# A change to a kernel

A Trainium2 kernel in Tile for eight cores. Each change is traced through the code before it is run; then its result is given, and at the end why.

## The inputs

From the reference program:

~~~python
kernel_name = 'mk_conv_preact_d1_conv_nchw8_9882b9'
_drawn_inputs = setup_float32
def setup_float32(seed: int = 0):
    np.random.seed(seed)
    _w = jnp.asarray
    def _rec_inputs():
        import jax
        import jax.numpy as jnp
        _gk = jax.random.key(0)
        x = -0.000125 + 0.9999 * jax.random.normal(jax.random.fold_in(_gk, 1), (32, 8, 256, 512), jnp.float32)
        return x
    x = _rec_inputs()
    def _L0_conv_setup():
        import jax, jax.numpy as jnp
        import numpy as np
        T, B, N, D = (32, 8, 256, 512)
        TAU = 2.0
        VTH = 1.0
        ALPHA = 4.0
        def _spike(v):
            s = jax.nn.sigmoid(ALPHA * v)
            return s + jax.lax.stop_gradient((v > 0).astype(v.dtype) - s)
        key = jax.random.key(0)
        k0, k1, k2 = jax.random.split(key, 3)
        scale = 1.0 / np.sqrt(D)
        return {'x': jax.random.normal(k0, (T, B, N, D), jnp.float32), 'tr_mx': jnp.zeros((B, N, D), jnp.float32), 'W_lif': jax.random.normal(k1, (D, D), jnp.float32) * scale, 'b_lif': jnp.zeros((D,), jnp.float32), 'W_rec': jax.random.normal(k2, (D, D), jnp.float32) * scale, 'b_rec': jnp.zeros((D,), jnp.float32)}
    _L0_conv_all = _L0_conv_setup()
    _L0_conv_in = {k: v for k, v in _L0_conv_all.items() if k in ('tr_mx', 'W_lif', 'b_lif', 'W_rec', 'b_rec', )}
    del _L0_conv_all
    return {
        "x": x,
        "L0_conv_tr_mx": _L0_conv_in["tr_mx"],
        "L0_conv_W_lif": _L0_conv_in["W_lif"],
        "L0_conv_b_lif": _L0_conv_in["b_lif"],
        "L0_conv_W_rec": _L0_conv_in["W_rec"],
        "L0_conv_b_rec": _L0_conv_in["b_rec"],
    }
def setup_float32(seed=0):
    import zlib
    import numpy as np
    out = dict(_drawn_inputs(seed))
    spreads = {'L0_conv_tr_mx': (0.0, 0.587), 'L0_conv_b_lif': (0.0, 0.1), 'L0_conv_b_rec': (0.0, 0.1)}
    factors = {}
    for name, (base, spread) in spreads.items():
        noise = np.random.default_rng([zlib.crc32(name.encode()), seed]).standard_normal(out[name].shape)
        drawn = base * np.exp(spread * noise) if base else spread * noise
        out[name] = jnp.asarray(drawn.astype(out[name].dtype))
    for name, factor in factors.items():
        out[name] = (out[name] * factor).astype(out[name].dtype)
    return out
def setup_inputs():
    return {k: jnp.asarray(v).astype(jnp.bfloat16) for k, v in setup_float32(0).items()}
~~~

## The kernel

This version passes the check below.

~~~python
import ml_dtypes
import numpy as np
from concourse import bass, mybir
from concourse.libnrt import (
    PhysicalAddress,
    get_dma_mask_from_physical,
    logical_to_physical_core_id,
)
A = mybir.AluOpType
AF = mybir.ActivationFunctionType
ET = mybir.EngineType
BF = mybir.dt.bfloat16
F32 = mybir.dt.float32
T, B, N, D = 32, 8, 256, 512
NARM = 256
RING = 5
EARLY = 12
CHUNK = 2
BATCHES = [1, 1] + [2] * 15
LOCAL = 6
POW = 2
OUTSTANDING = 2
LEAD = 7
XT = 18
def input_shard_spec():
    return {
        "x": (None, ("core_a", "core_b"), None, None),
        "L0_conv_tr_mx": (("core_a", "core_b", "hbm"), None, None),
    }
def _consts():
    c = np.zeros((128, 40), np.float32)
    c[:, 0:32] = 2.0 ** np.arange(32)[None, :]
    c[:, 32] = 1.0
    c[65, 33] = -1.0
    return c
def _constb():
    c = np.zeros((128, 384), np.float32)
    c[:, 0:128] = np.eye(128)
    c[:, [128 + 64, 128 + 65, 128 + 96]] = -1.0
    c[:, [256 + 0, 256 + 32]] = 1.0
    return c.astype(ml_dtypes.bfloat16)
def _sel():
    s = np.zeros((8, 8, 128), np.float32)
    for r in range(8):
        s[r, 2 * (r // 2) : 2 * (r // 2) + 2, :] = 1.0 / (2 * N * D)
    return s.reshape(64, 128)
def kernel(tc, ins, outs):
    nc = tc.nc
    x, out = ins["x"], outs[0]
    consts = nc.inline_tensor(_consts(), name="gn_consts")
    constb = nc.inline_tensor(_constb(), name="gn_constb")
    seld = nc.inline_tensor(_sel(), name="gn_sel")
    batch_of, starts = {}, []
    t0 = 0
    for j, n in enumerate(BATCHES):
        starts.append(t0)
        for t in range(t0, t0 + n):
            batch_of[t] = j
        t0 += n
    with (
        tc.tile_pool(name="const", bufs=1) as cp,
        tc.tile_pool(name="work", bufs=2) as wp,
        tc.tile_pool(name="pst", bufs=1, space=bass.MemoryType.PSUM) as pst,
        tc.tile_pool(name="ps1", bufs=2, space=bass.MemoryType.PSUM) as ps1,
        tc.tile_pool(name="ps2", bufs=2, space=bass.MemoryType.PSUM) as ps2,
        tc.tile_pool(name="pss", bufs=1, space=bass.MemoryType.PSUM) as pss,
    ):
        ring = [cp.tile([128, 8, 2 * D], BF, name=f"ring{i}") for i in range(RING)]
        recvs = {j: cp.tile([8, 2 * n], F32, name=f"recv{j}") for j, n in enumerate(BATCHES) if starts[j] >= LOCAL}
        xs, xo = {}, {}
        cst = cp.tile([128, 40], F32, name="cst")
        onesn = cp.tile([128, 128], F32, name="onesn")
        half = cp.tile([128, 32], F32, name="half")
        cbf = cp.tile([128, 384], BF, name="cbf")
        sel = cp.tile([8, 128], F32, name="sel")
        wlh = [cp.tile([128, 2, D], BF, name=f"wl{k}") for k in range(2)]
        wl = [wlh[k // 2][:, k % 2, :] for k in range(4)]
        ones1 = cp.tile([128, 1], BF, name="ones1")
        both0 = cp.tile([128, 2, 2 * D], BF, name="both0")
        wr = cp.tile([128, 4, D], BF, name="wr")
        bl = cp.tile([1, D], BF, name="bl")
        br = cp.tile([128, 2, D], BF, name="br")
        lst = cp.tile([128, D], BF, name="lst")
        warm = cp.tile([128, 128], BF, name="warm")
        ident = cbf[:, 0:128]
        mem = cp.tile([128, 2 * D], BF, name="mem", tag="xx", bufs=XT)
        for t in range(T):
            if t < EARLY:
                xs[t] = cp.tile([128, 2 * D], BF, name=f"x{t}", tag="xx", bufs=XT)
            else:
                xs[t] = cp.tile([128, 2 * D], BF, name=f"x{t}")
        chunks = [list(range(t, min(T, t + CHUNK))) for t in range(EARLY, T, CHUNK)]
        def load_x(t):
            src = x[t, bass.ds(own, 1)].rearrange("o (p q) d -> p (o q d)", q=2)
            nc.sync.dma_start(out=xs[t][:], in_=src)
        def load_other(t):
            src = x[t, bass.ds(1 - own, 1)].rearrange("o (p q) d -> p (o q d)", q=2)
            xo[t] = wp.tile([128, 2 * D], BF, name=f"xo{t}", tag="xo", bufs=4)
            nc.sync.dma_start(out=xo[t][:], in_=src)
        with (
            tc.collective(
                replica_groups=[list(range(8))],
                shared_outs=[r[:] for r in ring] + [r[:] for r in recvs.values()] + [xs[t][:] for t in range(EARLY, T)],
                sems=len(recvs) + 2 * RING + 2 + len(chunks),
            ) as cc,
            tc.manual_schedule(),
        ):
            sems = list(cc.sems)
            st_sems = {j: sems.pop() for j in recvs}
            arr_sems = [sems.pop() for _ in range(RING)]
            credits = [sems.pop() for _ in range(RING)]
            fed = [sems.pop() for _ in chunks]
            told = sems.pop()
            arr_half = sems.pop()
            parts = {}
            negm, rstd, rs2, R = {}, {}, {}, {}
            def part(j, o=""):
                if (j, o) not in parts:
                    parts[j, o] = cp.tile([128, 2 * BATCHES[j]], F32, name=f"part{o}{j}")
                return parts[j, o]
            def add_up(t, src, o="", on_dve=False):
                j = batch_of[t]
                i = t - starts[j]
                p = part(j, o)[:, i : i + 1]
                if on_dve:
                    jd = wp.tile([128, 2 * D], BF, name="jd", bufs=1)
                    nc.vector.tensor_scalar(jd[:], src[:], 1.0, 0.0, op0=A.mult, op1=A.add, accum_out=p)
                else:
                    ja = wp.tile([128, 2 * D], BF, name="ja", bufs=1)
                    nc.scalar.activation(ja[:], src[:], AF.Identity, accum_out=p)
            summed = {}
            def sum_both(j):
                n = BATCHES[j]
                sums = pss.tile([128, n], F32, name="sums", tag="st")
                todo = [(i, src[starts[j] + i], c) for i in range(n) for src in (xs, xo) for c in range(8)]
                for k, (i, src, c) in enumerate(todo):
                    nc.tensor.matmul(
                        sums[:, i : i + 1],
                        src[:, c * 128 : (c + 1) * 128],
                        ones1[:],
                        start=(k == 0),
                        stop=(k == len(todo) - 1),
                    )
                summed[j] = sums
            def sum_keep(j):
                nc.vector.tensor_copy(part(j)[:, 0 : BATCHES[j]], summed.pop(j)[:])
            def square_up(t, src, o=""):
                j = batch_of[t]
                n, i = BATCHES[j], t - starts[j]
                ja = wp.tile([128, 2 * D], BF, name="ja", bufs=1)
                nc.scalar.activation(ja[:], src[:], AF.Square, accum_out=part(j, o)[:, n + i : n + i + 1])
            def stats_send(j):
                n = BATCHES[j]
                loc = pss.tile([1, 2 * n], F32, name="loc", tag="st")
                nc.tensor.matmul(loc[:], cst[:, 32:33], part(j)[:], start=True, stop=True)
                mine = cp.tile([1, 2 * n], F32, name=f"mine{j}")
                nc.scalar.copy(mine[:], loc[:])
                inc = cc.remote_dma_broadcast_einops(
                    recvs[j][:], mine[:], remote_sem=st_sems[j], repeat="R p f -> S (R p) f"
                )
                cc.wait_inc(st_sems[j], inc, acquire=[recvs[j][:]])
            def stats_finish(j):
                n, s0 = BATCHES[j], starts[j]
                tot = pss.tile([128, 2 * n], F32, name="tot", tag="st")
                if s0 < LOCAL:
                    nc.tensor.matmul(tot[:], onesn[:], part(j)[:], start=True, stop=False)
                    nc.tensor.matmul(tot[:], onesn[:], part(j, "o")[:], start=False, stop=True)
                else:
                    nc.tensor.matmul(tot[:], sel[:], recvs[j][:], start=True, stop=True)
                ms = cp.tile([128, 2 * n], F32, name=f"ms{j}")
                m, e2 = ms[:, 0:n], ms[:, n : 2 * n]
                nm = cp.tile([128, n], F32, name=f"nm{j}")
                ve = cp.tile([128, n], F32, name=f"ve{j}")
                rd = cp.tile([128, n], F32, name=f"rd{j}")
                r2 = cp.tile([128, n], F32, name=f"r2{j}")
                sd = cp.tile([128, n], F32, name=f"sd{j}")
                rr = cp.tile([128, n], BF, name=f"rr{j}")
                for i in range(n):
                    t = s0 + i
                    negm[t] = nm[:, i : i + 1]
                    rstd[t] = rd[:, i : i + 1]
                    rs2[t] = r2[:, i : i + 1]
                    R[t] = rr[:, i : i + 1]
                nc.vector.tensor_copy(ms[:], tot[:])
                yield
                nc.vector.scalar_tensor_tensor(ve[:], m, -1.0, m, op0=A.mult, op1=A.mult)
                nc.vector.tensor_scalar(nm[:], m, -1.0, None, op0=A.mult)
                yield
                nc.vector.tensor_tensor(ve[:], ve[:], e2, op=A.add)
                nc.vector.tensor_copy(rr[64:128, :], ms[64:128, 0:n])
                yield
                nc.vector.tensor_scalar(ve[:], ve[:], 0.0, 1e-5, op0=A.max, op1=A.add)
                nc.vector.tensor_tensor(rr[96:128, :], ms[96:128, 0:n], rr[96:128, :], op=A.subtract)
                if s0 < POW:
                    nc.gpsimd.tensor_tensor(rd[:], ve[:], half[:, 0:n], op=A.pow)
                    yield
                    nc.vector.tensor_tensor(rr[0:64, :], ve[0:64, :], rd[0:64, :], op=A.mult)
                    nc.vector.tensor_tensor(sd[:], ve[:], rd[:], op=A.mult)
                    nc.vector.tensor_tensor(r2[:], rd[:], cst[:, s0 : s0 + n], op=A.mult)
                else:
                    nc.scalar.activation(sd[:], ve[:], AF.Sqrt)
                    yield
                    nc.vector.tensor_copy(rr[0:64, :], sd[0:64, :])
                    nc.vector.reciprocal(rd[:], sd[:])
                    yield
                    nc.vector.tensor_tensor(r2[:], rd[:], cst[:, s0 : s0 + n], op=A.mult)
                nc.vector.tensor_tensor(rr[32:64, :], sd[32:64, :], rr[32:64, :], op=A.subtract)
            pending = []
            def small(k=1):
                for _ in range(k):
                    while pending:
                        try:
                            next(pending[0])
                            break
                        except StopIteration:
                            pending.pop(0)
            half_a, half_b = range(2), range(2, 4)
            xT, xm, p1, g = {}, {}, {}, {}
            state = {}
            def transposed(block):
                pt = pst.tile([128, 4, 256], BF, name="pt")
                for k in range(4):
                    for q in range(2):
                        a = q * D + k * 128
                        nc.tensor.transpose(pt[:, k, q * 128 : (q + 1) * 128], block(slice(a, a + 128)), ident)
                return pt
            def first(t):
                if t == 0:
                    pt = transposed(lambda c: both0[:, bass.ds(own_pe, 1), c].rearrange("p o f -> p (o f)"))
                else:
                    pt = transposed(lambda c: xs[t][:, c])
                xT[t] = cp.tile([128, 4, 256], BF, name=f"xT{t}", tag="xx", bufs=XT)
                i = t - starts[batch_of[t]]
                total = part(batch_of[t])[:, i : i + 1]
                if t == 0:
                    nc.vector.tensor_copy(xT[t][:], pt[:])
                elif t < LOCAL:
                    nc.scalar.activation(xT[t][:], pt[:], AF.Copy)
                else:
                    nc.scalar.activation(xT[t][:], pt[:], AF.Identity, accum_out=total)
            def center(t):
                xm[t] = wp.tile([128, 4, 256], BF, name="xm")
                if t == 0:
                    nc.gpsimd.tensor_scalar(xm[t][:], xT[t][:], negm[t], None, op0=A.add)
                    return
                nc.scalar.activation(xm[t][:], xT[t][:], AF.Identity, bias=negm[t])
            def shifted(t):
                src = xs[t][:]
                if t == 0:
                    src = both0[:, bass.ds(own_pool, 1), :].rearrange("p o f -> p (o f)")
                nc.gpsimd.tensor_tensor(xs[t][:], src, br[:].rearrange("p q d -> p (q d)"), op=A.add)
            def product_raw(t, part=range(4), ks=range(4)):
                if t not in p1:
                    p1[t] = ps1.tile([128, 4, 256], F32, name="p1")
                for e in part:
                    for k in ks:
                        nc.tensor.matmul(
                            p1[t][:, e, :],
                            wl[k][:, e * 128 : (e + 1) * 128],
                            xT[t][:, k, :],
                            start=(k == 0 and e % 2 == 0),
                            stop=False,
                        )
            def product_bias(t):
                for e in range(4):
                    nc.tensor.matmul(
                        p1[t][:, e, :],
                        lst[:, e * 128 : (e + 1) * 128],
                        R[t].broadcast_to([128, 256]),
                        start=False,
                        stop=(e % 2 == 1),
                    )
            def charge(t):
                Y = wp.tile([128, 4, 256], F32, name="Y", bufs=1)
                nc.vector.scalar_tensor_tensor(Y[:], p1[t][:], rs2[t], state["u"][:], op0=A.mult, op1=A.add)
                state["Y"] = Y
            def gate(t):
                g[t] = wp.tile([128, 4, 256], BF, name="g")
                nc.vector.scalar_tensor_tensor(
                    g[t][:], state["Y"][:], float(2.0 ** (t + 1)), xm[t][:], op0=A.is_le, op1=A.mult
                )
            def reset(t):
                u = wp.tile([128, 4, 256], F32, name="u", bufs=1)
                nc.vector.scalar_tensor_tensor(
                    u[:], state["Y"][:], float(2.0 ** (t + 1)), state["Y"][:], op0=A.is_le, op1=A.mult
                )
                state["u"] = u
            p2s = {}
            def second(t, halves=range(2)):
                for q in halves:
                    p2 = ps2.tile([128, D], F32, name="p2")
                    for k in range(4):
                        nc.tensor.matmul(
                            p2[:], g[t][:, k, q * 128 : (q + 1) * 128], wr[:, k, :], start=(k == 0), stop=(k == 3)
                        )
                    p2s[t, q] = p2
            def final(t, q):
                nc.vector.scalar_tensor_tensor(
                    ring[t % RING][:, 0, q * D : (q + 1) * D],
                    p2s.pop((t, q))[:],
                    rstd[t],
                    xs[t][:, q * D : (q + 1) * D],
                    op0=A.mult,
                    op1=A.add,
                )
            def phys(lg, r, par):
                return PhysicalAddress.from_phys(logical_to_physical_core_id(lg - lg % 8 + r, par, trn_type="TRN2"))
            def engines_for(me, peers):
                masks = {i: get_dma_mask_from_physical(me.phys, peers[i].phys) for i in range(1, 8)}
                engs = {}
                for i in sorted(masks, key=lambda i: bin(masks[i]).count("1")):
                    engs[i] = next(e for e in range(16) if masks[i] >> e & 1 and e not in engs.values())
                return engs
            feeds = {c + 4: c for c in range(len(chunks))}
            def ship(t, half=None):
                s, nxt = t % RING, (t + 1) % RING
                slot = ring[s][:] if half is None else ring[s][:, :, half * D : (half + 1) * D]
                arrived = arr_half if half == 0 else arr_sems[s]
                for arm in tc.SwitchCoreId([ET.Pool], n=NARM):
                    lg, par = arm.logical, arm.node_id_4 & 1
                    r = lg % 8
                    peers = [phys(lg, i, par) for i in range(8)]
                    c = feeds.get(t)
                    if c is not None and r == 1:
                        mask = get_dma_mask_from_physical(arm.pa.phys, peers[0].phys)
                        for i in chunks[c]:
                            cc.remote_dma(
                                xs[i][:],
                                xo[i][:],
                                remote_sem=fed[c],
                                pid=peers[0].pnc,
                                routing_id=peers[0].rid,
                                dma_engine_mask=mask,
                            )
                    if c is not None and r == 0:
                        mask = get_dma_mask_from_physical(peers[1].phys, arm.pa.phys)
                        cc.wait_inc(
                            fed[c], len(chunks[c]) * bin(mask).count("1"), acquire=[xs[i][:] for i in chunks[c]]
                        )
                    if r != 0:
                        mask = get_dma_mask_from_physical(arm.pa.phys, peers[0].phys)
                        if t >= RING:
                            cc.wait_inc(credits[s], 1, block_collective=True)
                        cc.remote_dma(
                            slot[:, r, :],
                            slot[:, 0, :],
                            remote_sem=arrived,
                            pid=peers[0].pnc,
                            routing_id=peers[0].rid,
                            dma_engine_mask=mask,
                        )
                    else:
                        if half == 0:
                            cc.wait_entry_barrier(synchronizes=[ring[s][:]])
                        if RING <= t + 1 < T:
                            engs = engines_for(arm.pa, peers)
                            cc.remote_sem_update(
                                credits[nxt],
                                pid=peers[1].pnc,
                                routing_id=peers[1].rid,
                                dma_engine_mask=1 << engs[1],
                                release=[ring[nxt][:]],
                                local_sem=told,
                            )
                            cc.remote_dma_fused(
                                [
                                    bass.RemoteDMATransfer(
                                        dma_engine_mask=1 << engs[i],
                                        srcs=[],
                                        dsts=[
                                            bass.Dst(None, rid=peers[i].rid, pnc=peers[i].pnc, write_sem=credits[nxt].sem)
                                        ],
                                        alu_op=bass.HOSTGEN_ALU_COPY,
                                    )
                                    for i in range(2, 8)
                                ],
                                local_sem=told,
                            )
                        if t == T - 1:
                            cc.wait_inc(told, 7 * (T - RING), block_collective=True)
                        tot = sum(bin(get_dma_mask_from_physical(p.phys, peers[0].phys)).count("1") for p in peers[1:])
                        cc.wait_inc(arrived, tot, acquire=[slot])
            pieces = []
            def store(t, half=None):
                slot = ring[t % RING][:]
                dst = out[t].rearrange("b (p q) d -> p b (q d)", q=2)
                with tc.If(pid == 0):
                    for i in range(2 if half is None else 1):
                        if half is None:
                            part = (slice(None), slice(4 * i, 4 * i + 4), slice(None))
                        else:
                            part = (slice(None), slice(None), slice(half * D, half * D + D))
                        if len(pieces) >= OUTSTANDING:
                            nc.sync.keepalive_nop([nc.sync.lower_ap(pieces[-OUTSTANDING])])
                        nc.sync.dma_start(out=dst[part], in_=slot[part])
                        pieces.append(dst[part])
            wld = ins["L0_conv_W_lif"][:, :].rearrange("(h k p) e -> h p k e", p=128, k=2)
            nc.scalar.dma_start(out=cbf[:], in_=constb[:, :])
            for i in range(2):
                nc.sync.dma_start(out=both0[:, i, :], in_=x[0, i].rearrange("(p q) d -> p (q d)", q=2))
            nc.scalar.dma_start(out=wlh[0][:], in_=wld[0])
            nc.sync.dma_start(out=wlh[1][:], in_=wld[1])
            nc.scalar.dma_start(out=mem[:], in_=ins["L0_conv_tr_mx"][0].rearrange("(p q) d -> p (q d)", q=2))
            nc.gpsimd.dma_start(out=cst[:], in_=consts[:, :])
            nc.gpsimd.dma_start(out=bl[:], in_=ins["L0_conv_b_lif"][:].rearrange("(o d) -> o d", o=1))
            pid = nc.sync.partition_id()
            own = pid % 2
            own_pe = nc.tensor.partition_id() % 2
            own_pool = nc.gpsimd.partition_id() % 2
            nc.vector.memset(warm[:], 0.0)
            nc.vector.memset(onesn[:], 1.0 / (2 * N * D))
            nc.vector.memset(half[:], -0.5)
            nc.vector.memset(ones1[:], 1.0)
            for j in range(1, len(BATCHES) - len(recvs)):
                nc.vector.memset(part(j, "o")[:, 0 : BATCHES[j]], 0.0)
            wact = cp.tile([128, 8], F32, name="wact")
            nc.vector.memset(wact[:], 0.0)
            nc.scalar.activation(wact[:], wact[:], AF.Sqrt)
            load_x(1)
            load_other(1)
            nc.sync.dma_start(out=wr[:], in_=ins["L0_conv_W_rec"][:, :].rearrange("(k p) e -> p k e", p=128))
            nc.sync.dma_start(
                out=br[:],
                in_=ins["L0_conv_b_rec"][:].rearrange("(o q d) -> o q d", o=1, q=1).broadcast_to([128, 2, D]),
            )
            load_x(2)
            load_other(2)
            load_x(3)
            load_other(3)
            nc.sync.dma_start(out=sel[:], in_=seld[bass.ds(pid * 8, 8), :])
            load_x(4)
            load_other(4)
            for t in range(5, EARLY):
                load_x(t)
            def busy(n):
                wps = ps2.tile([128, D], F32, name="p2")
                for _ in range(n):
                    nc.tensor.matmul(wps[:], warm[:], warm[:, 0:1].broadcast_to([128, D]), start=True, stop=True)
            busy(6)
            add_up(0, both0[:, 0, :], "", True)
            square_up(0, both0[:, 0, :])
            add_up(0, both0[:, 1, :], "o", True)
            first(0)
            square_up(0, both0[:, 1, :], "o")
            rows = ps2.tile([128, D], F32, name="p2")
            for k in range(4):
                nc.tensor.matmul(rows[:], cbf[:, 128:256], wl[k], start=(k == 0), stop=False)
            fin = stats_finish(0)
            for _ in range(4):
                next(fin)
            nc.tensor.matmul(rows[:], cbf[0:1, 256:384], bl[:], start=False, stop=True)
            rowh = wp.tile([128, D], BF, name="rowh", tag="jd", bufs=1)
            nc.scalar.copy(rowh[:], rows[:])
            nc.vector.scalar_tensor_tensor(lst[:], rowh[:], cst[:, 33:34], rows[:], op0=A.mult, op1=A.add)
            for _ in fin:
                pass
            center(0)
            product_raw(0, half_a)
            square_up(1, xs[1])
            memt = transposed(lambda c: mem[:, c])
            u0 = wp.tile([128, 4, 256], F32, name="u", bufs=1)
            nc.scalar.activation(u0[:], memt[:], AF.Copy)
            state["u"] = u0
            product_raw(0, half_b)
            product_bias(0)
            square_up(1, xo[1], "o")
            def paced(t):
                if t < 3 or t - 3 >= len(chunks):
                    return
                c = chunks[t - 3]
                nc.sync.keepalive_nop([nc.sync.lower_ap(xm[t][:])])
                with tc.If(pid != 0):
                    for i in c:
                        load_x(i)
                for i in c:
                    xo[i] = wp.tile([128, 2 * D], BF, name=f"xo{i}", tag="xo", bufs=4)
                with tc.If(pid == 1):
                    for i in c:
                        nc.sync.dma_start(out=xo[i][:], in_=x[i, 0].rearrange("(p q) d -> p (q d)", q=2))
            def ship_out(t, half=None):
                ship(t, half)
                store(t, half)
            def finish(t):
                pending.append(stats_finish(batch_of[t]))
                small()
            def square_own(*ts):
                for t in ts:
                    if t < T:
                        square_up(t, xs[t])
            def square_other(t):
                square_up(t, xo[t], "o")
            def take(*ts):
                for t in ts:
                    if t < T:
                        first(t)
            def tell(t):
                if t < T and t >= LOCAL and (t == T - 1 or batch_of[t + 1] != batch_of[t]):
                    stats_send(batch_of[t])
            charge(0)
            first(1)
            sum_both(1)
            sum_keep(1)
            gate(0)
            finish(1)
            shifted(0)
            product_raw(1, half_a)
            second(0, [0])
            small(3)
            square_up(2, xs[2])
            square_up(2, xo[2], "o")
            reset(0)
            center(1)
            small(9)
            final(0, 0)
            ship_out(0, 0)
            product_raw(1, half_b)
            product_bias(1)
            square_own(3)
            take(2)
            sum_both(2)
            sum_keep(2)
            second(0, [1])
            shifted(1)
            square_other(3)
            charge(1)
            gate(1)
            final(0, 1)
            ship_out(0, 1)
            take(3)
            product_raw(2, half_a)
            finish(2)
            small(3)
            product_raw(2, half_b)
            second(1, [0])
            shifted(2)
            square_own(4)
            center(2)
            reset(1)
            small(9)
            product_bias(2)
            second(1, [1])
            take(4)
            final(1, 0)
            square_other(4)
            load_other(5)
            charge(2)
            final(1, 1)
            ship_out(1)
            product_raw(3)
            product_bias(3)
            sum_both(3)
            shifted(3)
            square_own(5)
            gate(2)
            second(2)
            take(5)
            square_other(5)
            sum_keep(3)
            reset(2)
            center(3)
            final(2, 0)
            finish(4)
            shifted(4)
            take(6)
            square_own(6)
            charge(3)
            small(1)
            final(2, 1)
            ship_out(2)
            paced(3)
            product_raw(4)
            take(7)
            gate(3)
            small(2)
            square_own(7)
            center(4)
            second(3, [0])
            tell(7)
            reset(3)
            small(9)
            product_bias(4)
            second(3, [1])
            final(3, 0)
            shifted(5)
            take(8)
            square_own(8)
            charge(4)
            final(3, 1)
            ship_out(3)
            paced(4)
            product_raw(5)
            product_bias(5)
            take(9)
            square_own(9)
            gate(4)
            second(4)
            tell(9)
            center(5)
            reset(4)
            final(4, 0)
            shifted(6)
            take(10)
            square_own(10)
            charge(5)
            final(4, 1)
            ship_out(4)
            paced(5)
            finish(6)
            product_raw(6)
            take(11)
            small(2)
            gate(5)
            small()
            second(5)
            center(6)
            square_own(11)
            reset(5)
            take(12)
            square_own(12)
            tell(11)
            small(9)
            product_bias(6)
            final(5, 0)
            shifted(7)
            for t in range(6, T):
                if t + 2 < T and starts[batch_of[t + 2]] == t + 2:
                    pending.append(stats_finish(batch_of[t + 2]))
                    steps = (1, 1, 2)
                else:
                    steps = (1, 9, 0)
                charge(t)
                small(steps[0])
                final(t - 1, 1)
                small(steps[1])
                ship_out(t - 1)
                paced(t)
                if t + 1 < T:
                    product_raw(t + 1)
                    product_bias(t + 1)
                if t + 2 < T:
                    shifted(t + 2)
                take(t + LEAD)
                square_own(t + LEAD)
                gate(t)
                second(t)
                if t + 1 < T:
                    center(t + 1)
                tell(t + LEAD)
                small(steps[2])
                reset(t)
                final(t, 0)
            final(T - 1, 1)
            ship_out(T - 1)
~~~

## The check

Each version is built for the chip and then run in the instruction-level simulator with its race detector on. The run must end, and the outputs must be finite and agree with the reference within bounds. A version can fail by a data race, a semaphore race, a deadlock, NaN or inf, wrong values, a read of memory that it has not written, or a refusal by the build. The simulator fills memory that was never written with NaN and refuses most reads of bytes that still belong to an earlier tile. Tile gives a tile its slot at its first write; tiles of one tag take their slots in the order in which the code first writes them, while other ready work may be reordered; a deadlock over slots is found when the kernel is built.

## Change 1, to the kernel above

~~~diff
--- before.py
+++ after.py
@@ -17,11 +17,11 @@
 EARLY = 12
 CHUNK = 2
 BATCHES = [1, 1] + [2] * 15
-LOCAL = 6
+LOCAL = 8
 POW = 2
 OUTSTANDING = 2
-LEAD = 7
-XT = 18
+LEAD = 4
+XT = 16
 def input_shard_spec():
     return {
         "x": (None, ("core_a", "core_b"), None, None),
@@ -39,17 +39,17 @@
     c[:, [128 + 64, 128 + 65, 128 + 96]] = -1.0
     c[:, [256 + 0, 256 + 32]] = 1.0
     return c.astype(ml_dtypes.bfloat16)
-def _sel():
-    s = np.zeros((8, 8, 128), np.float32)
-    for r in range(8):
-        s[r, 2 * (r // 2) : 2 * (r // 2) + 2, :] = 1.0 / (2 * N * D)
-    return s.reshape(64, 128)
+def _pick():
+    s = np.zeros((8, 128, 2, 128), np.float32)
+    s[1:, :, 0] = 1.0 / (2 * N * D)
+    s[0, :, 1] = 1.0 / (2 * N * D)
+    return s.reshape(1024, 256)
 def kernel(tc, ins, outs):
     nc = tc.nc
     x, out = ins["x"], outs[0]
     consts = nc.inline_tensor(_consts(), name="gn_consts")
     constb = nc.inline_tensor(_constb(), name="gn_constb")
-    seld = nc.inline_tensor(_sel(), name="gn_sel")
+    pickd = nc.inline_tensor(_pick(), name="gn_pick")
     batch_of, starts = {}, []
     t0 = 0
     for j, n in enumerate(BATCHES):
@@ -66,20 +66,20 @@
         tc.tile_pool(name="pss", bufs=1, space=bass.MemoryType.PSUM) as pss,
     ):
         ring = [cp.tile([128, 8, 2 * D], BF, name=f"ring{i}") for i in range(RING)]
-        recvs = {j: cp.tile([8, 2 * n], F32, name=f"recv{j}") for j, n in enumerate(BATCHES) if starts[j] >= LOCAL}
+        msgs = {j: cp.tile([128, 2 * n], F32, name=f"msg{j}") for j, n in enumerate(BATCHES) if starts[j] >= LOCAL}
         xs, xo = {}, {}
         cst = cp.tile([128, 40], F32, name="cst")
         onesn = cp.tile([128, 128], F32, name="onesn")
         half = cp.tile([128, 32], F32, name="half")
         cbf = cp.tile([128, 384], BF, name="cbf")
-        sel = cp.tile([8, 128], F32, name="sel")
+        pick = cp.tile([128, 256], F32, name="pick")
         wlh = [cp.tile([128, 2, D], BF, name=f"wl{k}") for k in range(2)]
         wl = [wlh[k // 2][:, k % 2, :] for k in range(4)]
         ones1 = cp.tile([128, 1], BF, name="ones1")
         both0 = cp.tile([128, 2, 2 * D], BF, name="both0")
         wr = cp.tile([128, 4, D], BF, name="wr")
         bl = cp.tile([1, D], BF, name="bl")
-        br = cp.tile([128, 2, D], BF, name="br")
+        br = cp.tile([128, 1, D], BF, name="br")
         lst = cp.tile([128, D], BF, name="lst")
         warm = cp.tile([128, 128], BF, name="warm")
         ident = cbf[:, 0:128]
@@ -93,20 +93,21 @@
         def load_x(t):
             src = x[t, bass.ds(own, 1)].rearrange("o (p q) d -> p (o q d)", q=2)
             nc.sync.dma_start(out=xs[t][:], in_=src)
+        xo_ring = [cp.tile([128, 2 * D], BF, name=f"xo{i}") for i in range(6)]
         def load_other(t):
             src = x[t, bass.ds(1 - own, 1)].rearrange("o (p q) d -> p (o q d)", q=2)
-            xo[t] = wp.tile([128, 2 * D], BF, name=f"xo{t}", tag="xo", bufs=4)
+            xo[t] = xo_ring[t % 6]
             nc.sync.dma_start(out=xo[t][:], in_=src)
         with (
             tc.collective(
                 replica_groups=[list(range(8))],
-                shared_outs=[r[:] for r in ring] + [r[:] for r in recvs.values()] + [xs[t][:] for t in range(EARLY, T)],
-                sems=len(recvs) + 2 * RING + 2 + len(chunks),
+                shared_outs=[r[:] for r in ring] + [r[:] for r in msgs.values()] + [xs[t][:] for t in range(EARLY, T)],
+                sems=len(msgs) + 2 * RING + 2 + len(chunks),
             ) as cc,
             tc.manual_schedule(),
         ):
             sems = list(cc.sems)
-            st_sems = {j: sems.pop() for j in recvs}
+            st_sems = {j: sems.pop() for j in msgs}
             arr_sems = [sems.pop() for _ in range(RING)]
             credits = [sems.pop() for _ in range(RING)]
             fed = [sems.pop() for _ in chunks]
@@ -128,11 +129,12 @@
                 else:
                     ja = wp.tile([128, 2 * D], BF, name="ja", bufs=1)
                     nc.scalar.activation(ja[:], src[:], AF.Identity, accum_out=p)
-            summed = {}
-            def sum_both(j):
+            summed, comb = {}, {}
+            def sum_up(j):
                 n = BATCHES[j]
                 sums = pss.tile([128, n], F32, name="sums", tag="st")
-                todo = [(i, src[starts[j] + i], c) for i in range(n) for src in (xs, xo) for c in range(8)]
+                srcs = (xs, xo) if starts[j] < EARLY else (xo,)
+                todo = [(i, src[starts[j] + i], c) for i in range(n) for src in srcs for c in range(8)]
                 for k, (i, src, c) in enumerate(todo):
                     nc.tensor.matmul(
                         sums[:, i : i + 1],
@@ -142,31 +144,30 @@
                         stop=(k == len(todo) - 1),
                     )
                 summed[j] = sums
-            def sum_keep(j):
-                nc.vector.tensor_copy(part(j)[:, 0 : BATCHES[j]], summed.pop(j)[:])
+            def combine(j):
+                n = BATCHES[j]
+                comb[j] = cp.tile([128, 2 * n], F32, name=f"comb{j}")
+                if starts[j] < EARLY:
+                    nc.vector.tensor_copy(comb[j][:, 0:n], summed.pop(j)[:])
+                else:
+                    nc.vector.tensor_tensor(comb[j][:, 0:n], summed.pop(j)[:], part(j)[:, 0:n], op=A.add)
+                nc.vector.tensor_tensor(comb[j][:, n : 2 * n], part(j)[:, n : 2 * n], part(j, "o")[:, n : 2 * n], op=A.add)
             def square_up(t, src, o=""):
                 j = batch_of[t]
                 n, i = BATCHES[j], t - starts[j]
                 ja = wp.tile([128, 2 * D], BF, name="ja", bufs=1)
                 nc.scalar.activation(ja[:], src[:], AF.Square, accum_out=part(j, o)[:, n + i : n + i + 1])
-            def stats_send(j):
-                n = BATCHES[j]
-                loc = pss.tile([1, 2 * n], F32, name="loc", tag="st")
-                nc.tensor.matmul(loc[:], cst[:, 32:33], part(j)[:], start=True, stop=True)
-                mine = cp.tile([1, 2 * n], F32, name=f"mine{j}")
-                nc.scalar.copy(mine[:], loc[:])
-                inc = cc.remote_dma_broadcast_einops(
-                    recvs[j][:], mine[:], remote_sem=st_sems[j], repeat="R p f -> S (R p) f"
-                )
-                cc.wait_inc(st_sems[j], inc, acquire=[recvs[j][:]])
             def stats_finish(j):
                 n, s0 = BATCHES[j], starts[j]
                 tot = pss.tile([128, 2 * n], F32, name="tot", tag="st")
-                if s0 < LOCAL:
+                if s0 == 0:
                     nc.tensor.matmul(tot[:], onesn[:], part(j)[:], start=True, stop=False)
                     nc.tensor.matmul(tot[:], onesn[:], part(j, "o")[:], start=False, stop=True)
+                elif s0 < LOCAL:
+                    nc.tensor.matmul(tot[:], onesn[:], comb[j][:], start=True, stop=True)
                 else:
-                    nc.tensor.matmul(tot[:], sel[:], recvs[j][:], start=True, stop=True)
+                    nc.tensor.matmul(tot[:], pick[:, 0:128], comb[j][:], start=True, stop=False)
+                    nc.tensor.matmul(tot[:], pick[:, 128:256], msgs[j][:], start=False, stop=True)
                 ms = cp.tile([128, 2 * n], F32, name=f"ms{j}")
                 m, e2 = ms[:, 0:n], ms[:, n : 2 * n]
                 nm = cp.tile([128, n], F32, name=f"nm{j}")
@@ -234,7 +235,7 @@
                 total = part(batch_of[t])[:, i : i + 1]
                 if t == 0:
                     nc.vector.tensor_copy(xT[t][:], pt[:])
-                elif t < LOCAL:
+                elif t < EARLY:
                     nc.scalar.activation(xT[t][:], pt[:], AF.Copy)
                 else:
                     nc.scalar.activation(xT[t][:], pt[:], AF.Identity, accum_out=total)
@@ -245,10 +246,11 @@
                     return
                 nc.scalar.activation(xm[t][:], xT[t][:], AF.Identity, bias=negm[t])
             def shifted(t):
-                src = xs[t][:]
+                dst = xs[t][:].rearrange("p (q d) -> p q d", q=2)
+                src = dst
                 if t == 0:
-                    src = both0[:, bass.ds(own_pool, 1), :].rearrange("p o f -> p (o f)")
-                nc.gpsimd.tensor_tensor(xs[t][:], src, br[:].rearrange("p q d -> p (q d)"), op=A.add)
+                    src = both0[:, bass.ds(own_pool, 1), :].rearrange("p o (q d) -> p (o q) d", q=2)
+                nc.gpsimd.tensor_tensor(dst, src, br[:].broadcast_to([128, 2, D]), op=A.add)
             def product_raw(t, part=range(4), ks=range(4)):
                 if t not in p1:
                     p1[t] = ps1.tile([128, 4, 256], F32, name="p1")
@@ -311,7 +313,8 @@
                 for i in sorted(masks, key=lambda i: bin(masks[i]).count("1")):
                     engs[i] = next(e for e in range(16) if masks[i] >> e & 1 and e not in engs.values())
                 return engs
-            feeds = {c + 4: c for c in range(len(chunks))}
+            feeds = {2 * c + 6: c for c in range(len(chunks))}
+            news = {starts[j] - 3: j for j in msgs}
             def ship(t, half=None):
                 s, nxt = t % RING, (t + 1) % RING
                 slot = ring[s][:] if half is None else ring[s][:, :, half * D : (half + 1) * D]
@@ -321,6 +324,20 @@
                     r = lg % 8
                     peers = [phys(lg, i, par) for i in range(8)]
                     c = feeds.get(t)
+                    j = news.get(t)
+                    if j is not None and r == 1:
+                        mask = get_dma_mask_from_physical(arm.pa.phys, peers[0].phys)
+                        cc.remote_dma(
+                            msgs[j][:],
+                            comb[j][:],
+                            remote_sem=st_sems[j],
+                            pid=peers[0].pnc,
+                            routing_id=peers[0].rid,
+                            dma_engine_mask=mask,
+                        )
+                    if j is not None and r == 0:
+                        mask = get_dma_mask_from_physical(peers[1].phys, arm.pa.phys)
+                        cc.wait_inc(st_sems[j], bin(mask).count("1"), acquire=[msgs[j][:]])
                     if c is not None and r == 1:
                         mask = get_dma_mask_from_physical(arm.pa.phys, peers[0].phys)
                         for i in chunks[c]:
@@ -406,13 +423,15 @@
             pid = nc.sync.partition_id()
             own = pid % 2
             own_pe = nc.tensor.partition_id() % 2
-            own_pool = nc.gpsimd.partition_id() % 2
+            pid_pool = nc.gpsimd.partition_id()
+            own_pool = pid_pool % 2
             nc.vector.memset(warm[:], 0.0)
             nc.vector.memset(onesn[:], 1.0 / (2 * N * D))
             nc.vector.memset(half[:], -0.5)
             nc.vector.memset(ones1[:], 1.0)
-            for j in range(1, len(BATCHES) - len(recvs)):
-                nc.vector.memset(part(j, "o")[:, 0 : BATCHES[j]], 0.0)
+            with tc.If(pid_pool != 0):
+                for j in msgs:
+                    nc.gpsimd.memset(msgs[j][:], 0.0)
             wact = cp.tile([128, 8], F32, name="wact")
             nc.vector.memset(wact[:], 0.0)
             nc.scalar.activation(wact[:], wact[:], AF.Sqrt)
@@ -421,16 +440,17 @@
             nc.sync.dma_start(out=wr[:], in_=ins["L0_conv_W_rec"][:, :].rearrange("(k p) e -> p k e", p=128))
             nc.sync.dma_start(
                 out=br[:],
-                in_=ins["L0_conv_b_rec"][:].rearrange("(o q d) -> o q d", o=1, q=1).broadcast_to([128, 2, D]),
+                in_=ins["L0_conv_b_rec"][:].rearrange("(o q d) -> o q d", o=1, q=1).broadcast_to([128, 1, D]),
             )
             load_x(2)
             load_other(2)
             load_x(3)
             load_other(3)
-            nc.sync.dma_start(out=sel[:], in_=seld[bass.ds(pid * 8, 8), :])
-            load_x(4)
-            load_other(4)
-            for t in range(5, EARLY):
+            nc.sync.dma_start(out=pick[:], in_=pickd[bass.ds(pid * 128, 128), :])
+            for t in range(4, 7):
+                load_x(t)
+                load_other(t)
+            for t in range(7, EARLY):
                 load_x(t)
             def busy(n):
                 wps = ps2.tile([128, D], F32, name="p2")
@@ -464,19 +484,20 @@
             product_raw(0, half_b)
             product_bias(0)
             square_up(1, xo[1], "o")
+            def load_rest(*ts):
+                for t in ts:
+                    with tc.If(pid != 0):
+                        load_other(t)
             def paced(t):
-                if t < 3 or t - 3 >= len(chunks):
+                if t < 5 or t % 2 == 0 or (t - 5) // 2 >= len(chunks):
                     return
-                c = chunks[t - 3]
+                c = chunks[(t - 5) // 2]
                 nc.sync.keepalive_nop([nc.sync.lower_ap(xm[t][:])])
                 with tc.If(pid != 0):
                     for i in c:
                         load_x(i)
-                for i in c:
-                    xo[i] = wp.tile([128, 2 * D], BF, name=f"xo{i}", tag="xo", bufs=4)
-                with tc.If(pid == 1):
                     for i in c:
-                        nc.sync.dma_start(out=xo[i][:], in_=x[i, 0].rearrange("(p q) d -> p (q d)", q=2))
+                        load_other(i)
             def ship_out(t, half=None):
                 ship(t, half)
                 store(t, half)
@@ -493,13 +514,10 @@
                 for t in ts:
                     if t < T:
                         first(t)
-            def tell(t):
-                if t < T and t >= LOCAL and (t == T - 1 or batch_of[t + 1] != batch_of[t]):
-                    stats_send(batch_of[t])
+            first(1)
+            sum_up(1)
             charge(0)
-            first(1)
-            sum_both(1)
-            sum_keep(1)
+            combine(1)
             gate(0)
             finish(1)
             shifted(0)
@@ -517,121 +535,152 @@
             product_bias(1)
             square_own(3)
             take(2)
-            sum_both(2)
-            sum_keep(2)
             second(0, [1])
+            sum_up(2)
             shifted(1)
             square_other(3)
             charge(1)
             gate(1)
+            combine(2)
+            finish(2)
             final(0, 1)
             ship_out(0, 1)
             take(3)
-            product_raw(2, half_a)
-            finish(2)
+            product_raw(2)
             small(3)
-            product_raw(2, half_b)
-            second(1, [0])
+            second(1)
             shifted(2)
             square_own(4)
             center(2)
             reset(1)
             small(9)
             product_bias(2)
-            second(1, [1])
             take(4)
             final(1, 0)
             square_other(4)
-            load_other(5)
+            load_other(7)
             charge(2)
             final(1, 1)
             ship_out(1)
+            load_rest(8)
             product_raw(3)
             product_bias(3)
-            sum_both(3)
             shifted(3)
             square_own(5)
+            square_other(5)
             gate(2)
             second(2)
+            sum_up(3)
+            center(3)
+            reset(2)
+            final(2, 0)
+            combine(3)
             take(5)
-            square_other(5)
-            sum_keep(3)
-            reset(2)
-            center(3)
-            final(2, 0)
+            shifted(4)
+            charge(3)
             finish(4)
-            shifted(4)
-            take(6)
-            square_own(6)
-            charge(3)
-            small(1)
             final(2, 1)
             ship_out(2)
-            paced(3)
+            load_rest(9)
+            small()
+            gate(3)
             product_raw(4)
-            take(7)
-            gate(3)
             small(2)
-            square_own(7)
+            square_own(6)
             center(4)
-            second(3, [0])
-            tell(7)
+            second(3)
             reset(3)
             small(9)
             product_bias(4)
-            second(3, [1])
+            square_other(6)
+            take(6)
             final(3, 0)
             shifted(5)
-            take(8)
-            square_own(8)
             charge(4)
             final(3, 1)
             ship_out(3)
-            paced(4)
+            load_rest(10)
             product_raw(5)
             product_bias(5)
-            take(9)
-            square_own(9)
+            square_own(7)
+            square_other(7)
             gate(4)
             second(4)
-            tell(9)
+            sum_up(4)
             center(5)
+            take(7)
             reset(4)
             final(4, 0)
+            combine(4)
             shifted(6)
-            take(10)
-            square_own(10)
+            square_own(8)
             charge(5)
+            finish(6)
             final(4, 1)
             ship_out(4)
+            load_rest(11)
             paced(5)
-            finish(6)
+            small()
+            gate(5)
             product_raw(6)
-            take(11)
             small(2)
-            gate(5)
-            small()
+            center(6)
+            square_other(8)
+            square_own(9)
             second(5)
-            center(6)
-            square_own(11)
             reset(5)
-            take(12)
-            square_own(12)
-            tell(11)
             small(9)
             product_bias(6)
+            square_other(9)
+            take(8)
+            sum_up(5)
             final(5, 0)
+            combine(5)
             shifted(7)
-            for t in range(6, T):
-                if t + 2 < T and starts[batch_of[t + 2]] == t + 2:
-                    pending.append(stats_finish(batch_of[t + 2]))
-                    steps = (1, 1, 2)
-                else:
-                    steps = (1, 9, 0)
+            charge(6)
+            final(5, 1)
+            ship_out(5)
+            product_raw(7)
+            product_bias(7)
+            take(9)
+            square_own(10)
+            gate(6)
+            second(6)
+            center(7)
+            square_other(10)
+            reset(6)
+            final(6, 0)
+            finish(8)
+            small(9 - 6)
+            shifted(8)
+            take(10)
+            charge(7)
+            small()
+            final(6, 1)
+            small(9)
+            ship_out(6)
+            paced(7)
+            product_raw(8)
+            product_bias(8)
+            take(11)
+            square_own(11)
+            gate(7)
+            second(7)
+            center(8)
+            square_other(11)
+            sum_up(6)
+            reset(7)
+            final(7, 0)
+            combine(6)
+            shifted(9)
+            for t in range(8, T):
+                fresh = t + 2 < T and starts[batch_of[t + 2]] == t + 2
                 charge(t)
-                small(steps[0])
+                if not fresh:
+                    small()
                 final(t - 1, 1)
-                small(steps[1])
+                if not fresh:
+                    small(9)
                 ship_out(t - 1)
                 paced(t)
                 if t + 1 < T:
@@ -645,9 +694,15 @@
                 second(t)
                 if t + 1 < T:
                     center(t + 1)
-                tell(t + LEAD)
-                small(steps[2])
+                if t + LEAD < T:
+                    square_other(t + LEAD)
                 reset(t)
                 final(t, 0)
+                if fresh:
+                    finish(t + 2)
+                    small(3)
+                elif t + LEAD < T:
+                    sum_up(batch_of[t + LEAD])
+                    combine(batch_of[t + LEAD])
             final(T - 1, 1)
             ship_out(T - 1)
~~~

### Trace

1. Hunks in order.
   - `LOCAL` 6→8, `LEAD` 7→4, `XT` 18→16 (tag "xx").
   - `_sel` becomes `_pick`, with a [128,256] tile.
   - `recvs` become `msgs` [128,2n]; `br` shrinks to [128,1,D].
   - The tag "xo" becomes six fixed `xo_ring` tiles.
   - `shared_outs` and the semaphore count follow `msgs`.
   - `sum_both`/`sum_keep` become `sum_up`/`combine`; `stats_send` and `tell` go.
   - `stats_finish` reads `comb`, `pick`, `msgs`.
   - `first` switches at `EARLY`; `shifted` uses a 3-D view.
   - `feeds` is re-indexed; `news` sends `comb` from core 1 to core 0.
   - `part(j,"o")` memsets go; `msgs` memsets come under `pid_pool != 0`.
   - Loads, `load_rest`, `paced` and the whole schedule are rewritten.

2. Semaphores. Batch starts are 0,1,2,4,6,8,…,30, so `msgs` holds j=5..16, 12 entries. Chunks number 10. The pops are 12+5+5+10+2=34, and `len(msgs) + 2 * RING + 2 + len(chunks)` is 34. The counts match.

3. SBUF, which is nearly full, in bytes per partition with small tiles at 32. Before: xx 36864, xo 8192, sel 512, br 2048, recv 13·32=416, mine 416, parts 21·32=672; total 49120. After: 32768, 12288, pick 1024, br 1024, msgs 384, comb 16·32=512, parts 34·32=1088; total 49088. This is 32 bytes less than a layout that fits. PSUM keeps one "st" bank, 1+4+2+1=8.

4. Could `XT`=16 starve? Tiles first written: mem, xs1..11, xT0, xT1, xs0, xT2: 16. At `take(3)` mem, xT0, xT1 and xs0 (`final(0, 1)`) are finished; live are xs1..11, xT2, xT3: 13. At `take(4)`: xs1..11, xT3, xT4: 13. At `take(5)`: xs2..11, xT4, xT5: 12. It falls afterwards.
   A strict rotation would tie xT9 to xs6, and `final(6, 1)` sits behind a Sqrt that follows `take(9)` on ScalarE. The earlier version under rotation would tie xT11 to xs6 with `center(6)` behind `take(11)`, and it builds. Slots therefore come from whatever is free, and 13 fits in 16.

5. Is every `xo_ring` slot written before it is read, core 0 included? Unconditional loads cover t=1..7: slots 1,2,3,4,5,0,1. Core 0 skips t≥8, so `square_other(8)` there reads x[2] from slot 2: initialised and finite.
   Reuse elsewhere: load 7 takes slot 1 after `sum_up(1)` and `square_up(1, xo[1], "o")`; 8 and 9 follow `sum_up(2)`; 10 and 11 follow `sum_up(3)`; 12 and 13 in `paced(5)` follow `sum_up(4)`; 14 and 15 in `paced(7)` follow `sum_up(5)`; 16 in `paced(9)` follows `sum_up(6)`. Chunk c is sent in `ship(2c+6)` and its slots are reloaded in `paced(2c+11)`. These are tracked accesses of one tile, so each reload waits for earlier readers.

6. Does stale xo harm core 0? `s[0, :, 1]` is the scale and `s[0, :, 0]` is zero, so finite `comb` is multiplied by 0 and `msgs` counts. On the others the second half is 0 and `msgs` is memset to 0. Core 1's own plus other rows are the same pair of batches core 0 needs. Row `pid * 128` of the (1024,256) layout selects the right table.

7. Is `msgs` sent after it is computed and received before use? `news` = {5:5, 7:6, 9:7, …, 27:16}. `combine(5)` precedes `ship_out(5)`, and `finish(8)` follows it. `combine(6)` precedes the loop; `ship(7)` is in trip 8, whose end calls `finish(10)`. Trip 9 combines batch_of[13]=7, `ship(9)` is in trip 10, then `finish(12)`. Last: trip 27 combines 16, `ship(27)` is in trip 28, then `finish(30)`. Core 0 waits `bin(mask).count("1")` on a semaphore used once, from the one sender with that mask. Each `comb` and `msgs` tile has its own name and is never reused.

8. Can the waits form a cycle? In `ship(5)` core 1 sends `comb` before `cc.wait_inc(credits[s], 1, ...)`; core 0 waits for it before giving credit for 6, while credit for 5 came in `ship(4)`. Feeds likewise leave before the credit wait, in `ship(6)`, after `paced(5)` loaded 12 and 13. No cycle arises. `take(12)` is in trip 8, after `ship(6)`; chunk 9 arrives in `ship(24)`, trip 25, before `take(30)` in trip 26.

9. Raw xs must be consumed before `shifted` adds the bias. `sum_up(2)` precedes `shifted(2)` with `take(2)`, and `square_own(3)` and `take(3)` precede `shifted(3)`. `sum_up(3)` precedes `shifted(4)`; `sum_up(4)` precedes `shifted(6)`; `sum_up(5)` precedes `shifted(8)`; `sum_up(6)` precedes `shifted(10)` in trip 8. All hold.

10. Do `comb` columns have writers? Sums below `EARLY` come from both sources through the PE; batch 12 onward adds `part(j)[:, 0:n]`, which `first` accumulates once t≥12. Squares own and other appear for 1..11 explicitly and for 12..31 in the loop, before each `combine`. The removed "o" memsets covered columns that only batch 0 still reads, and `add_up` writes those.
    In `sum_up`, column 1 begins without `start`; the Trainium skill's PSUM page says bits cleared by the first matmul make such a write overwrite.

11. The single "st" bank: between each `sum_up` and its `combine` no `stats_finish` first step runs, so no `tot` blocks it. `combine` has one PSUM input at most per instruction, on VectorE, which that page permits.

12. Generator steps: six per batch after `POW`. `finish(8)`, `small(3)`, `small()`, `small(9)` finish it before `product_bias(8)` and `center(8)`. In the loop `finish` and `small(3)` run four steps, and the next odd trip completes before `product_bias(t+1)`. `pending` is empty at each `finish`. The p2 pairs are read before reuse: `final(6, 1)` before `second(7)`, `final(7, 1)` before `second(8)`.

13. Operands: GpSimd `shifted` touches SBUF only; `br` repeats by a zero step in [128,2,D], and (o q) with o=1 is one regular dim. `own_pool` stays a Pool value.

14. No fault stands. The riskiest access is core 0's `stats_finish` read of `msgs[j]`, closed by `cc.wait_inc(st_sems[j], bin(mask).count("1"), acquire=[msgs[j][:]])` in `ship(starts[j] - 3)`, ahead of every `finish`. The remaining doubt is slot allocation for "xx" and the builder's handling of the Pool conditional. The forecast is a pass.

Verdict before the run: it passes the check (chance of passing: 77 in 100).

### Result

The version passed the check.

## Why change 1 passed

A near version failed with a data race:

~~~text
concourse.bass_interp.WorkerRaceCondition: Worker process crashed during simulation: 1 (exit code 1)
Worker 1 raised bass_rust.RaceCondition: Multi-core race on msg5_117: prior op issued by core 0, current op issued by core 1 (detected on core 0)
WRITE(msg5_117) without proper synchronization with prior op WRITE(msg5_117) which is core 0 DVE instruction #5, but this WRITE is only synchronized with core 0 DVE instructions through #0.
Prior Instruction I-205 : DVE Memset wait:S[DMAHOSTGEN0_88]>=16 out=[dt.float32@msg5_117_set:[[4, 128], [1, 4]]] mode=Const constant=0  layer=timed_kernel
[cut]
~~~

From that version to this one:

~~~diff
--- before.py
+++ after.py
@@ -424,11 +424,13 @@
             own = pid % 2
             own_pe = nc.tensor.partition_id() % 2
-            own_pool = nc.gpsimd.partition_id() % 2
+            pid_pool = nc.gpsimd.partition_id()
+            own_pool = pid_pool % 2
             nc.vector.memset(warm[:], 0.0)
             nc.vector.memset(onesn[:], 1.0 / (2 * N * D))
             nc.vector.memset(half[:], -0.5)
             nc.vector.memset(ones1[:], 1.0)
-            for j in msgs:
-                nc.vector.memset(msgs[j][:], 0.0)
+            with tc.If(pid_pool != 0):
+                for j in msgs:
+                    nc.gpsimd.memset(msgs[j][:], 0.0)
             wact = cp.tile([128, 8], F32, name="wact")
             nc.vector.memset(wact[:], 0.0)
~~~

The easiest place to break was the first write of `msgs` on core 0. Core 1 pushes `comb[j][:]` into core 0's `msgs[j][:]`, and in `ship` this send stands ahead of `cc.wait_inc(credits[s], 1, block_collective=True)`, so no credit for that step orders it. Core 0's `cc.wait_inc(st_sems[j], ..., acquire=[msgs[j][:]])` holds no engine and protects only core 0's later accesses of `msgs`; it says nothing about an earlier local write against the incoming one.

The near version had core 0 run `nc.vector.memset(msgs[j][:], 0.0)`. The message names that `DVE Memset` on `msg5_117`, DVE instruction #5, against a write issued by core 1 that is synchronized only "through #0". Four vector memsets precede the loop, and batch 5 is its first, which fits #5.

Here `with tc.If(pid_pool != 0):` gives core 0 no local write, so the push is its only writer. The other cores receive no push; they still get zeros, so the zero half of `pick` meets finite data. The rule, from the message: a remote write needs synchronization with the receiver's earlier write of those bytes. Moving the memsets from VectorE to GpSimd without the conditional was not run, so nothing here shows what it would do.

The trace in hindsight. The forecast was right, but the deciding risk was not tested. Step 6 gives the memset for "the others" and never asks why core 0 must skip it; step 14 doubts slot allocation and "the builder's handling of the Pool conditional", and picks core 0's read of `msgs[j]` as the riskiest access instead of its first write.

Step 8: "core 0 waits for it before giving credit for 6" is false: that `wait_inc` lacks `block_collective=True`, so it holds later accesses of `msgs`, not the credit.
Step 10: "batch 12 onward" should be batch 7, which starts at 12. Its "columns that only batch 0 still reads" is false: the removed memsets covered batches 1 to 3, and nothing reads those columns now.

Step 4 inferred the slot choice from the earlier build. The pass settles both doubts of step 14 for the build and simulator; the chip was not run.

To carry over. When a change lets one core push into another's buffer, list every local write of that buffer on the receiver, initial memsets included, and find what the sender waits for after each. An `acquire=` wait on the receiver does not order its earlier writes.
